# The Pool engine's wait for the scan input `u` in the Mamba phase, with the dB·x products split between Pool and Vector

A Trainium2 kernel in raw Bass, reviewed for correctness before it was run.

## The reference

~~~python
import numpy as np
import jax
import jax.numpy as jnp
def _softmax(x, axis=-1):
    return jax.nn.softmax(x, axis=axis)
def _gelu(x):
    return jax.nn.gelu(x, approximate=True)
def _silu(x):
    return jax.nn.silu(x)
def _sigmoid(x):
    return jax.nn.sigmoid(x)
def _layernorm(x, axis=-1, eps=1e-05):
    m = jnp.mean(x, axis=axis, keepdims=True)
    v = jnp.var(x, axis=axis, keepdims=True)
    return (x - m) / jnp.sqrt(v + eps)
def _scatter_add(tgt, idx, src, axis=0):
    return tgt.at[idx].add(src)
def _segment_sum(src, seg, n):
    return jax.ops.segment_sum(src, seg, n)
kernel_name = 'mk_seq_postln_d1_jaxref_r4_b9f589'
def setup_inputs(seed: int=0):
    np.random.seed(seed)
    _w = jnp.asarray
    def _L0_attn_setup():
        import jax, jax.numpy as jnp
        import numpy as np
        DIM = 256
        D_STATE = 16
        D_CONV = 4
        EXPAND = 2
        D_INNER = EXPAND * DIM
        def _mamba_forward(x, W_in, conv_w, conv_b, W_x, W_dt, b_dt, A_log, D, W_out):
            b, seq_len, _ = x.shape
            x_and_res = x @ W_in.T
            xp, res = jnp.split(x_and_res, 2, axis=-1)
            xc = jnp.swapaxes(xp, 1, 2)
            xc = jax.lax.conv_general_dilated(xc, conv_w, window_strides=(1,), padding=[(D_CONV - 1, 0)], dimension_numbers=('NCH', 'OIH', 'NCH'), feature_group_count=D_INNER)
            xc = xc + conv_b[None, :, None]
            xc = jnp.swapaxes(xc, 1, 2)
            xc = jax.nn.silu(xc)
            ssm = xc @ W_x.T
            B = ssm[..., :D_STATE]
            C = ssm[..., D_STATE:2 * D_STATE]
            dt = ssm[..., 2 * D_STATE:]
            dt = jax.nn.softplus(dt @ W_dt.T + b_dt)
            A = -jnp.exp(A_log)
            def step(h, inp):
                xt, dt_t, B_t, C_t = inp
                A_disc = jnp.exp(A[None, None, :] * dt_t[:, :, None])
                h = A_disc * h + dt_t[:, :, None] * B_t[:, None, :] * xt[:, :, None]
                y_t = jnp.einsum('bed,bd->be', h, C_t) + D * xt
                return (h, y_t)
            h0 = jnp.zeros((b, D_INNER, D_STATE), dtype=x.dtype)
            xs = (jnp.swapaxes(xc, 0, 1), jnp.swapaxes(dt, 0, 1), jnp.swapaxes(B, 0, 1), jnp.swapaxes(C, 0, 1))
            _, ys = jax.lax.scan(step, h0, xs)
            y = jnp.swapaxes(ys, 0, 1)
            y = jax.nn.silu(y + res)
            return y @ W_out.T
        key = jax.random.key(seed)
        ks = jax.random.split(key, 9)
        b, seq = (2, 512)
        s = lambda k, shape, fan: jax.random.normal(k, shape, dtype=jnp.float32) * (1.0 / np.sqrt(fan))
        x = jax.random.normal(ks[0], (b, seq, DIM), dtype=jnp.float32)
        W_in = s(ks[1], (2 * D_INNER, DIM), DIM)
        conv_w = s(ks[2], (D_INNER, 1, D_CONV), D_CONV)
        conv_b = jnp.zeros((D_INNER,), dtype=jnp.float32)
        W_x = s(ks[3], (2 * D_STATE + 1, D_INNER), D_INNER)
        W_dt = s(ks[4], (D_INNER, 1), 1)
        b_dt = jnp.zeros((D_INNER,), dtype=jnp.float32)
        A_log = jnp.log(jnp.arange(1, D_STATE + 1, dtype=jnp.float32))
        D = jnp.ones((D_INNER,), dtype=jnp.float32)
        W_out = s(ks[5], (DIM, D_INNER), D_INNER)
        return {'x': x, 'W_in': W_in, 'conv_w': conv_w, 'conv_b': conv_b, 'W_x': W_x, 'W_dt': W_dt, 'b_dt': b_dt, 'A_log': A_log, 'D': D, 'W_out': W_out}
    _L0_attn_in = _L0_attn_setup()
    def _L0_ffn_setup():
        import jax, jax.numpy as jnp
        import numpy as np
        TOP_K = 2
        key = jax.random.key(seed)
        ks = jax.random.split(key, 5)
        B, N, C, FF, E = (2, 512, 256, 1024, 8)
        x = jax.random.normal(ks[0], (B, N, C), dtype=jnp.float32)
        router_w = jax.random.normal(ks[1], (E, C), dtype=jnp.float32) * 0.02
        lim1 = np.sqrt(6.0 / (FF + C))
        expert_w1 = jax.random.uniform(ks[2], (E, FF, C), dtype=jnp.float32, minval=-lim1, maxval=lim1)
        expert_b1 = jnp.zeros((E, FF), dtype=jnp.float32)
        expert_w2 = jax.random.uniform(ks[3], (E, C, FF), dtype=jnp.float32, minval=-lim1, maxval=lim1)
        expert_b2 = jnp.zeros((E, C), dtype=jnp.float32)
        return {'x': x, 'router_w': router_w, 'expert_w1': expert_w1, 'expert_b1': expert_b1, 'expert_w2': expert_w2, 'expert_b2': expert_b2}
    _L0_ffn_in = _L0_ffn_setup()
    _d = {'L0_attn_x': _L0_attn_in['x'], 'L0_attn_W_in': _L0_attn_in['W_in'], 'L0_attn_conv_w': _L0_attn_in['conv_w'], 'L0_attn_conv_b': _L0_attn_in['conv_b'], 'L0_attn_W_x': _L0_attn_in['W_x'], 'L0_attn_W_dt': _L0_attn_in['W_dt'], 'L0_attn_b_dt': _L0_attn_in['b_dt'], 'L0_attn_A_log': _L0_attn_in['A_log'], 'L0_attn_D': _L0_attn_in['D'], 'L0_attn_W_out': _L0_attn_in['W_out'], 'L0_ffn_router_w': _L0_ffn_in['router_w'], 'L0_ffn_expert_w1': _L0_ffn_in['expert_w1'], 'L0_ffn_expert_b1': _L0_ffn_in['expert_b1'], 'L0_ffn_expert_w2': _L0_ffn_in['expert_w2'], 'L0_ffn_expert_b2': _L0_ffn_in['expert_b2']}
    _x0 = _d['L0_attn_x']
    _d['L0_attn_x'] = jax.random.normal(jax.random.fold_in(jax.random.key(seed), 1), (4, 1024, 256), dtype=_x0.dtype)
    del _x0
    return _d
def reference(L0_attn_x, L0_attn_W_in, L0_attn_conv_w, L0_attn_conv_b, L0_attn_W_x, L0_attn_W_dt, L0_attn_b_dt, L0_attn_A_log, L0_attn_D, L0_attn_W_out, L0_ffn_router_w, L0_ffn_expert_w1, L0_ffn_expert_b1, L0_ffn_expert_w2, L0_ffn_expert_b2):
    def _L0_attn_ref(x, W_in, conv_w, conv_b, W_x, W_dt, b_dt, A_log, D, W_out):
        import jax, jax.numpy as jnp
        import numpy as np
        DIM = 256
        D_STATE = 16
        D_CONV = 4
        EXPAND = 2
        D_INNER = EXPAND * DIM
        def _mamba_forward(x, W_in, conv_w, conv_b, W_x, W_dt, b_dt, A_log, D, W_out):
            b, seq_len, _ = x.shape
            x_and_res = x @ W_in.T
            xp, res = jnp.split(x_and_res, 2, axis=-1)
            xc = jnp.swapaxes(xp, 1, 2)
            xc = jax.lax.conv_general_dilated(xc, conv_w, window_strides=(1,), padding=[(D_CONV - 1, 0)], dimension_numbers=('NCH', 'OIH', 'NCH'), feature_group_count=D_INNER)
            xc = xc + conv_b[None, :, None]
            xc = jnp.swapaxes(xc, 1, 2)
            xc = jax.nn.silu(xc)
            ssm = xc @ W_x.T
            B = ssm[..., :D_STATE]
            C = ssm[..., D_STATE:2 * D_STATE]
            dt = ssm[..., 2 * D_STATE:]
            dt = jax.nn.softplus(dt @ W_dt.T + b_dt)
            A = -jnp.exp(A_log)
            def step(h, inp):
                xt, dt_t, B_t, C_t = inp
                A_disc = jnp.exp(A[None, None, :] * dt_t[:, :, None])
                h = A_disc * h + dt_t[:, :, None] * B_t[:, None, :] * xt[:, :, None]
                y_t = jnp.einsum('bed,bd->be', h, C_t) + D * xt
                return (h, y_t)
            h0 = jnp.zeros((b, D_INNER, D_STATE), dtype=x.dtype)
            xs = (jnp.swapaxes(xc, 0, 1), jnp.swapaxes(dt, 0, 1), jnp.swapaxes(B, 0, 1), jnp.swapaxes(C, 0, 1))
            _, ys = jax.lax.scan(step, h0, xs)
            y = jnp.swapaxes(ys, 0, 1)
            y = jax.nn.silu(y + res)
            return y @ W_out.T
        return _mamba_forward(x, W_in, conv_w, conv_b, W_x, W_dt, b_dt, A_log, D, W_out)
    def _L0_ffn_ref(x, router_w, expert_w1, expert_b1, expert_w2, expert_b2):
        import jax, jax.numpy as jnp
        import numpy as np
        TOP_K = 2
        router_logits = jnp.einsum('bnc,ec->bne', x, router_w)
        router_probs = jax.nn.softmax(router_logits, axis=-1)
        expert_weights, expert_idx = jax.lax.top_k(router_probs, TOP_K)
        expert_weights = expert_weights / (expert_weights.sum(axis=-1, keepdims=True) + 1e-09)
        h = jnp.einsum('bnc,efc->bnef', x, expert_w1) + expert_b1
        h = jax.nn.gelu(h, approximate=False)
        out_all = jnp.einsum('bnef,ecf->bnec', h, expert_w2) + expert_b2
        out_k = jnp.take_along_axis(out_all, expert_idx[..., None], axis=2)
        return (out_k * expert_weights[..., None]).sum(axis=2)
    x = L0_attn_x
    x = _layernorm(x + _L0_attn_ref(x, L0_attn_W_in, L0_attn_conv_w, L0_attn_conv_b, L0_attn_W_x, L0_attn_W_dt, L0_attn_b_dt, L0_attn_A_log, L0_attn_D, L0_attn_W_out), axis=-1)
    x = _layernorm(x + _L0_ffn_ref(x, L0_ffn_router_w, L0_ffn_expert_w1, L0_ffn_expert_b1, L0_ffn_expert_w2, L0_ffn_expert_b2), axis=-1)
    return x
_drawn_inputs = setup_inputs
def setup_inputs(seed=0):
    import zlib
    import numpy as np
    out = dict(_drawn_inputs(seed))
    spreads = {'L0_attn_conv_b': (0.0, 0.1),
     'L0_attn_b_dt': (0.0, 0.1),
     'L0_attn_D': (1.0, 0.2),
     'L0_ffn_expert_b1': (0.0, 0.1),
     'L0_ffn_expert_b2': (0.0, 0.1)}
    factors = {}
    for name, (base, spread) in spreads.items():
        noise = np.random.default_rng([zlib.crc32(name.encode()), seed]).standard_normal(out[name].shape)
        drawn = base * np.exp(spread * noise) if base else spread * noise
        out[name] = jnp.asarray(drawn.astype(out[name].dtype))
    for name, factor in factors.items():
        out[name] = (out[name] * factor).astype(out[name].dtype)
    return out
~~~

## The kernel before

This version failed with a data race:

~~~text
RaceCondition: Single-core race (core 0)
READ(u) without proper synchronization with prior op WRITE(u) which is DVE instruction #32, but this READ is only synchronized with DVE instructions through #31.
Prior Instruction I-4520 : DVE TensorTensor wait:S[dt_done]>=1 out=[dt.float32@u_set:[[4096, 128], [1, 2048]]] in=[dt.float32@dt_set:[[4096, 128], [1, 2048]], dt.float32@xc_set:[[4096, 128], [1, 2048]]] op=AluOpType.mult  update:S[u_done]++1
Current Instruction I-6484 :  PL TensorTensor wait:S[carried_in]>=2 out=[dt.float32@arena_set+2053:[[24604, 128], [513, 4], [1, 512]]] in=[dt.float32@u_set:[[4096, 128], [1, 2048]], dt.float32@arena_set+22556:[[24604, 128], [0, 4], [1, 512]]] op=AluOpType.mult  update:S[dbx_pool]++1
~~~

Parts that the change does not touch are left out, as marked.

~~~python
from contextlib import ExitStack
import numpy as np
import concourse.bass as bass
from concourse import mybir
ALU = mybir.AluOpType
ACT = mybir.ActivationFunctionType
AXX = mybir.AxisListType.X
F32 = mybir.dt.float32
I32 = mybir.dt.int32
U32 = mybir.dt.uint32
F32R = mybir.dt.float32r
P = 128
SEQS, SEQ, DIM = 4, 1024, 256
INNER, STATE, TAPS = 512, 16, 4
FF, EXPERTS, TOPK = 1024, 8, 2
TOKENS = SEQS * SEQ
T = 512
BLOCKS = TOKENS // T
HALVES = SEQ // T
KC = DIM // P
EC = INNER // P
TT = T // P
ROW = DIM + 4
REGION = TOKENS + P
SLOTS = TOKENS * TOPK // P + EXPERTS - 1
TRASH = TOKENS * TOPK
EPS = 1e-5
S_RING = 4
P_RING = 3
B_RING = 3
C_RING = 2
C_LAG = 2
DA_RING = 3
PIECES, PW = 16, 256
W_LOADS = 4
W_RING = 3
Y_RING = 4
X_RING = 4
POOL_DBX = [0] + [1] * 13 + [0] + [1]
POOL_HC = [0] * STATE
def hold(eng, held):
    eng.sem_inc(held, 1)
def setup(nc, d, t):
    with ExitStack() as ctx:
        loaded = ctx.enter_context(nc.semaphore("setup_loaded"))
        pool_done = ctx.enter_context(nc.semaphore("setup_pool"))
        exp_done = ctx.enter_context(nc.semaphore("setup_exp"))
        dve_done = ctx.enter_context(nc.semaphore("setup_dve"))
# ... lines 49 to 92 left out
def mamba(nc, d, t):
    with ExitStack() as ctx:
        def sb(name, shape, dt=F32):
            return ctx.enter_context(nc.sbuf_tensor(name, shape, dt))
        def ps(name, shape):
            return ctx.enter_context(nc.psum_tensor(name, shape, F32))
        def sem(name):
            return ctx.enter_context(nc.semaphore(name))
# ... lines 101 to 143 left out
        MAX_J = TOKENS // P
# ... lines 145 to 222 left out
        block = ctx.enter_context(nc.Block())
        n_pd, n_ph = sum(POOL_DBX), sum(POOL_HC)
        def earlier(i, n, k):
            return (i, n - k) if n >= k else (i - 1, n - k + STATE)
# ... lines 227 to 230 left out
        def wait_dbx(eng, i, n):
            if not known_past(i):
                return
            if POOL_DBX[n]:
                eng.wait_ge(dbx_pool, n_pd * i + sum(POOL_DBX[:n + 1]))
            else:
                eng.wait_ge(dbx_dve, (STATE - n_pd) * i + n + 1 - sum(POOL_DBX[:n + 1]))
        def wait_hc(eng, i, n):
            if not known_past(i):
# ... lines 240 to 581 left out
        LINKS = 11
        PLACE_LINKS = 6
        @block.vector
        def _(dve):
            def step(i, half, scans, front, back, place):
# ... lines 587 to 594 left out
                    nc.vector.scalar_tensor_tensor(out=xc[:, fp, c, :], in0=src, scalar=t.conv_w[:, c, col:col + 1],
                                                   in1=xc[:, fp, c, :], op0=ALU.mult, op1=ALU.add)\
                        .then_inc(tap_done, 1)
                def step_sizes():
                    dve.wait_ge(ln_done, 2 * f + 2)
                    nc.vector.tensor_tensor(dt[:, fp], dt[:, fp], t.xp[:, :, 0:T], ALU.add).then_inc(dt_done, 1)
                    dve.wait_ge(dt_done, f + 1)
                    wait_dbx(dve, f - 2, STATE - 1)
                    nc.vector.tensor_tensor(u[:, fp], dt[:, fp], xc[:, fp], ALU.mult).then_inc(u_done, 1)
                def dbx(n):
                    wait_row(dve, b_loaded, i, n)
                    dve.wait_ge(carried_in, STATE * i + n + 1)
                    dve.wait_ge(u_done, i + 1)
                    nc.vector.tensor_tensor(scan[:, n % S_RING, :, 1:], u[:, par],
                                            b_row[:, n % B_RING:n % B_RING + 1, :].broadcast_to([P, EC, T]), ALU.mult)\
                        .then_inc(dbx_dve, 1)
                def hc(n):
                    wait_row(dve, c_loaded, i, n)
                    dve.wait_ge(scan_done, STATE * i + n + 1)
                    wait_past(dve, sum_done, STATE, *[(a, b + 1) for a, b in [slot_before(i, n, P_RING)]][0])
                    nc.vector.tensor_tensor(prod[:, n % P_RING], scan[:, n % S_RING, :, 1:],
                                            c_row[:, n % C_RING:n % C_RING + 1, :].broadcast_to([P, EC, T]), ALU.mult)\
                        .then_inc(hc_dve, 1)
                def recurrence(n):
                    dve.wait_ge(decay_done, STATE * i + n + 1)
                    dve.wait_ge(carried_in, STATE * i + n + 1)
                    wait_dbx(dve, i, n)
                    line = scan[:, n % S_RING].rearrange("p c t -> p (c t)")
                    nc.vector.tensor_tensor_scan(line, decay[:, n % DA_RING].rearrange("p c t -> p (c t)"), line,
                                                 0.0, ALU.mult, ALU.add).then_inc(scan_done, 1)
                def residual(j):
                    dve.wait_ge(outproj_done, 2 * r + j // 2 + 1)
                    if j == 0:
                        dve.wait_ge(xtok_loaded, 16 * (r + 1))
                        dve.wait_ge(x1_stored[rp], 8 * (r - rp) + 16)
                        dve.wait_ge(early_free, r + 1)
                    if j == 2:
                        dve.wait_ge(late_free, r + 1)
                    nc.vector.tensor_tensor(xrow[:, rp, j, 0:DIM], out_ps[:, j % 2, :], x_tok[:, j, :], ALU.add)\
                        .then_inc(pre_done, 1)
                def moments(j):
                    dve.wait_ge(pre_done, TT * r + j + 1)
                    nc.vector.bn_stats(stats[:, j, :], xrow[:, rp, j, 0:DIM]).then_inc(stats_done, 1)
                def variance():
                    dve.wait_ge(stats_done, TT * (r + 1))
                    wait_past(dve, x1_done, TT, r - 1, TT)
                    hold(dve, held_dve)
                    for j in range(TT):
                        last = nc.vector.bn_aggr(mv[:, j, :], stats[:, j, :])
                    last.then_inc(norm_chain, 1)
                    dve.wait_ge(norm_chain, 2 * r + 1)
                    nc.vector.tensor_scalar(var[:, TT:], mv[:, :, 0], -1.0, None, ALU.mult)
                    nc.vector.tensor_scalar(var[:, 0:TT], mv[:, :, 1], EPS, None, ALU.add).then_inc(norm_chain, 1)
                links, placed = [0], [0]
                def link(ins):
                    links[0] += 1
                    ins.then_inc(route, 1)
                    dve.wait_ge(route, LINKS * (i - 2) + links[0])
                def place_link(ins):
                    placed[0] += 1
                    ins.then_inc(place_chain, 1)
                    dve.wait_ge(place_chain, PLACE_LINKS * (i - 2) + placed[0])
                def router_shift():
                    dve.wait_ge(logit_ps_done, i - 1)
                    nc.vector.tensor_copy(logit[:].rearrange("p j e -> p (j e)"),
                                          aux_ps[:, 0:TT * EXPERTS]).then_inc(logit_done, 1)
                    dve.wait_ge(logit_done, i - 1)
                    link(nc.vector.tensor_reduce(mx[:], logit[:], AXX, ALU.max))
                    nc.vector.tensor_tensor(ex[:], logit[:], mx[:].unsqueeze(2).broadcast_to([P, TT, EXPERTS]),
                                            ALU.subtract).then_inc(shifted, 1)
                def router_top():
                    dve.wait_ge(ex_done, i - 1)
                    link(nc.vector.tensor_reduce(mx[:], ex[:], AXX, ALU.add))
                    link(nc.vector.reciprocal(mx[:], mx[:]))
                    link(nc.vector.tensor_tensor(ex[:], ex[:], mx[:].unsqueeze(2).broadcast_to([P, TT, EXPERTS]),
                                                 ALU.mult))
                    hold(dve, held_dve)
                    for j in range(TT):
                        last = nc.vector.max(top[:, j, :], ex[:, j, :])
                    link(last)
                    hold(dve, held_dve)
                    for j in range(TT):
                        last = nc.vector.max_index(idx[:, j, :], top[:, j, :], ex[:, j, :])
                    link(last)
                    link(nc.vector.scalar_tensor_tensor(out=mx[:], in0=top[:, :, 0], scalar=1e-9, in1=top[:, :, 1],
                                                        op0=ALU.add, op1=ALU.add))
                    link(nc.vector.reciprocal(mx[:], mx[:]))
                    link(nc.vector.tensor_tensor(wk[:], top[:, :, 0:TOPK],
                                                 mx[:].unsqueeze(2).broadcast_to([P, TT, TOPK]), ALU.mult))
                    link(nc.vector.tensor_copy(ek[:], idx[:, :, 0:TOPK]))
                    link(nc.vector.tensor_tensor(
                        onehot[:].rearrange("p j k e -> p (j k) e"),
                        t.iota_ef[:].unsqueeze(1).broadcast_to([P, TT * TOPK, EXPERTS]),
                        ek[:].rearrange("p j k -> p (j k)").unsqueeze(2).broadcast_to([P, TT * TOPK, EXPERTS]),
                        ALU.is_equal))
                    nc.vector.tensor_tensor(member[:, 0:TT], onehot[:, :, 0, :], onehot[:, :, 1, :], ALU.add)\
                        .then_inc(member_done, 1)
                    assert links[0] == LINKS, links
                def router_place():
                    dve.wait_ge(rank_ps_done, i - 1)
                    place_link(nc.vector.tensor_tensor(rank[:], out_ps[:, 0, 0:TT * EXPERTS].rearrange("p (j e) -> p j e",
                                                                                                e=EXPERTS),
                                                 t.base[:].unsqueeze(1).broadcast_to([P, TT, EXPERTS]), ALU.add))
                    nc.vector.tensor_tensor(t.base[:], t.base[:], out_ps[:, 0, TT * EXPERTS:(TT + 1) * EXPERTS],
                                            ALU.add).then_inc(rank_read, 1)
                    for k in range(TOPK):
                        place_link(nc.vector.tensor_tensor(onehot[:, :, k, :], onehot[:, :, k, :], rank[:], ALU.mult))
                    place_link(nc.vector.tensor_reduce(rk[:], onehot[:], AXX, ALU.add))
                    place_link(nc.vector.scalar_tensor_tensor(out=rk[:], in0=ek[:], scalar=float(REGION), in1=rk[:],
                                                        op0=ALU.mult, op1=ALU.add))
                    nc.vector.tensor_copy(pos[:, par], rk[:])
                    nc.vector.tensor_copy(xrow[:, par, :, DIM:DIM + 2], wk[:, :, 0:1].broadcast_to([P, TT, 2]))
                    nc.vector.tensor_copy(xrow[:, par, :, DIM + 2], wk[:, :, 1])
                    dve.wait_ge(rank_read, i - 1)
                    place_link(nc.vector.tensor_copy(xrow[:, par, :, DIM + 3], t.token2[:]))
                    nc.vector.tensor_copy(xrow[:, par, :, DIM + 1], ek[:, :, 0])
                    nc.vector.tensor_scalar(t.token2[:], t.token2[:], float(TOPK * T), None, ALU.add)\
                        .then_inc(pos_done, 1)
                    dve.wait_ge(pos_done, i - 1)
                    assert placed[0] == PLACE_LINKS, placed
                for n in range(STATE):
                    if scans:
                        if not POOL_DBX[n]:
                            dbx(n)
                        recurrence(n)
                        if n >= 1 and not POOL_HC[n - 1]:
                            hc(n - 1)
                    if place and n == 3:
                        router_shift()
                    if front:
                        if 4 <= n <= 7:
                            for k in range(1, TAPS):
                                tap(n - 4, k)
                    if back and (n == 5 or n == 9):
                        for j in range(2) if n == 5 else range(2, TT):
                            residual(j)
                        for j in range(2) if n == 5 else range(2, TT):
                            moments(j)
                    if place and n == 8:
                        router_top()
                    if back:
                        if n == 10:
                            variance()
                    if place and n == 13:
                        router_place()
                    if front and n == 14:
                        step_sizes()
                if scans and not POOL_HC[STATE - 1]:
                    hc(STATE - 1)
            def tables():
                links = [0]
                def link(ins):
                    links[0] += 1
                    ins.then_inc(chain, 1)
                    dve.wait_ge(chain, links[0])
                dve.wait_ge(made, 4)
                dve.wait_ge(sum_done, STATE * BLOCKS)
                link(nc.vector.tensor_copy(tail_f[:], tail_i[:]))
                link(nc.vector.memset(tail_row[:], 0.0))
                link(nc.vector.memset(tail_row[:, DIM + 1:DIM + 2], -1.0))
                link(nc.vector.tensor_copy(tail_row[:, DIM + 3:DIM + 4], pad_i[:]))
                link(nc.vector.tensor_tensor(tail_f[:], tail_f[:], t.base[:], ALU.add))
                nc.vector.tensor_copy(t.tail_at[:], tail_f[:]).then_inc(tails_known, 1)
                link(nc.vector.tensor_copy(thresholds[:], thresholds_i[:]))
                link(nc.vector.tensor_copy(t.slot_f[:], slot_i[:]))
                link(nc.vector.tensor_tensor(over[:], t.base[:].unsqueeze(2).broadcast_to([P, EXPERTS, MAX_J]),
                                             thresholds[:].unsqueeze(1).broadcast_to([P, EXPERTS, MAX_J]), ALU.is_gt))
                link(nc.vector.tensor_reduce(n_slots[:], over[:], AXX, ALU.add))
                link(nc.vector.tensor_tensor_scan(ends[:], t.ones[:, 0:EXPERTS], n_slots[:], 0.0, ALU.mult, ALU.add))
                link(nc.vector.tensor_tensor(passed[:], t.slot_f[:].unsqueeze(2).broadcast_to([P, SLOTS, EXPERTS]),
                                             ends[:].unsqueeze(1).broadcast_to([P, SLOTS, EXPERTS]), ALU.is_ge))
                link(nc.vector.tensor_reduce(t.slot_e[:], passed[:], AXX, ALU.add))
                link(nc.vector.tensor_tensor(passed[:], passed[:],
                                             n_slots[:].unsqueeze(1).broadcast_to([P, SLOTS, EXPERTS]), ALU.mult))
                link(nc.vector.tensor_reduce(slot_start[:], passed[:], AXX, ALU.add))
                link(nc.vector.tensor_scalar(slot_valid[:], t.slot_e[:], float(EXPERTS), None, ALU.is_lt))
                link(nc.vector.tensor_tensor(slot_start[:], t.slot_f[:], slot_start[:], ALU.subtract))
                link(nc.vector.tensor_scalar(slot_start[:], slot_start[:], float(P), None, ALU.mult))
                link(nc.vector.scalar_tensor_tensor(out=slot_start[:], in0=t.slot_e[:], scalar=float(REGION),
                                                    in1=slot_start[:], op0=ALU.mult, op1=ALU.add))
                link(nc.vector.tensor_tensor(slot_start[:], slot_start[:], slot_valid[:], ALU.mult))
                link(nc.vector.tensor_scalar(t.slot_e[:], t.slot_e[:], float(EXPERTS - 1), None, ALU.min))
                link(nc.vector.tensor_scalar(slot_valid[:], slot_valid[:], -float(EXPERTS * REGION),
                                             float(EXPERTS * REGION), ALU.mult, ALU.add))
                link(nc.vector.tensor_tensor(slot_start[:], slot_start[:], slot_valid[:], ALU.add))
                link(nc.vector.tensor_scalar(t.slot_f[:], t.slot_f[:], float(P), None, ALU.mult))
                link(nc.vector.tensor_copy(t.slot_ei[:], t.slot_e[:]))
                link(nc.vector.tensor_scalar(t.ends_i[:], ends[:], 1.0, None, ALU.add))
                link(nc.vector.tensor_copy(t.slot_row[:], slot_start[:]))
            nc.vector.memset(member[:, TT, :], 0.0)
            for k in range(DA_RING):
                nc.vector.memset(decay[:, k, :, 0:1], 0.0).then_inc(cut_done, 1)
            dve.wait_ge(cut_done, DA_RING)
            steps(dve, step)
            tables()
        @block.gpsimd
        def _(pool):
            def step(i, half, scans, front, back, place):
                f, r, par, rp = i + 1, i - 1, half, 1 - half
                def dbx(n):
                    if n == 0:
                        pool.wait_ge(u_done, i + 1)
                    wait_row(pool, b_loaded, i, n)
                    pool.wait_ge(carried_in, STATE * i + n + 1)
                    nc.gpsimd.tensor_tensor(scan[:, n % S_RING, :, 1:], u[:, par],
                                            b_row[:, n % B_RING:n % B_RING + 1, :].broadcast_to([P, EC, T]), ALU.mult)\
                        .then_inc(dbx_pool, 1)
                def hc(n):
                    wait_row(pool, c_loaded, i, n)
                    pool.wait_ge(scan_done, STATE * i + n + 1)
                    wait_past(pool, sum_done, STATE, *[(a, b + 1) for a, b in [slot_before(i, n, P_RING)]][0])
                    nc.gpsimd.tensor_tensor(prod[:, n % P_RING], scan[:, n % S_RING, :, 1:],
                                            c_row[:, n % C_RING:n % C_RING + 1, :].broadcast_to([P, EC, T]), ALU.mult)\
                        .then_inc(hc_pool, 1)
                def rstds():
                    pool.wait_ge(norm_chain, 2 * r + 2)
                    nc.gpsimd.tensor_tensor(rstd[:], var[:, 0:TT], t.minus_half[:], ALU.pow).then_inc(rstd_done, 1)
                    pool.wait_ge(rstd_done, 2 * r + 1)
                    nc.gpsimd.tensor_tensor(shift[:], var[:, TT:], rstd[:], ALU.mult).then_inc(rstd_done, 1)
                def low_part(a, n):
                    pool.wait_ge(high_done, PIECES * a + n + 1)
                    nc.gpsimd.tensor_tensor(parts[:, n % 2, 1].bitcast(F32R), raw[:, n % 2], parts[:, n % 2, 0],
                                            ALU.subtract).then_inc(low_done, 1)
                def send_rows(b, k, j):
                    if j == 0:
                        pool.wait_ge(pos_done, b + 1)
                        pool.wait_ge(x1_done, TT * (b + 1))
                        hold(pool, held_pool)
                    for c in range(TOPK):
                        pool.indirect_dma_start(
                            out=d.rows, out_offset=bass.IndirectOffsetOnAxis(ap=pos[:, k, j, c:c + 1], axis=0),
                            in_=xrow[:, k, j, :], in_offset=None)\
                            .then_inc((early_sent if j < TT // 2 else late_sent)[k], 16)
                def sent(sems, free):
                    pool.wait_ge(sems[rp], 4 * TT * TOPK * (i - 3 - rp) + 8 * TT * TOPK)
                    pool.sem_inc(free, 1)
                if isinstance(i, int) and i == BLOCKS + 1:
                    pool.wait_ge(sum_done, STATE * BLOCKS)
                    for out, pattern, base, channel in ((thresholds_i, [[P, MAX_J]], 0, 0), (slot_i, [[1, SLOTS]], 0, 0),
                                                        (tail_i, [[REGION, EXPERTS]], 0, 0), (pad_i, [[0, 1]], TRASH - 1, 1)):
                        nc.gpsimd.iota(out, pattern=pattern, base=base, channel_multiplier=channel).then_inc(made, 1)
                for n in range(STATE):
                    if scans:
                        if POOL_DBX[n]:
                            dbx(n)
                        if n >= 1 and POOL_HC[n - 1]:
                            hc(n - 1)
                    if (scans and n >= 1) or (n == 0 and back):
                        low_part(*earlier(i, n, 1))
                    if not isinstance(i, int) or i >= 3:
                        if n == 2:
                            sent(early_sent, early_free)
                        if n == 5:
                            send_rows(i - 3, rp, 2)
                        if n == 6:
                            send_rows(i - 3, rp, 3)
                        if n == 7:
                            sent(late_sent, late_free)
                    if back and n == 12:
                        rstds()
                    if place and n >= 14:
                        send_rows(i - 2, par, n - 14)
                if scans and POOL_HC[STATE - 1]:
                    hc(STATE - 1)
            pool.sem_inc(early_free, 2)
            pool.sem_inc(late_free, 2)
            steps(pool, step)
            for j in range(2, TT):
                for c in range(TOPK):
                    pool.indirect_dma_start(
                        out=d.rows, out_offset=bass.IndirectOffsetOnAxis(ap=pos[:, 1, j, c:c + 1], axis=0),
                        in_=xrow[:, 1, j, :], in_offset=None).then_inc(late_sent[1], 16)
            for k in range(2):
                pool.wait_ge(early_sent[k], 8 * TT * TOPK * BLOCKS // 2)
                pool.wait_ge(late_sent[k], 8 * TT * TOPK * BLOCKS // 2)
def experts(nc, d, t):
    with ExitStack() as ctx:
        def sb(name, shape, dt=F32):
            return ctx.enter_context(nc.sbuf_tensor(name, shape, dt))
        def ps(name, shape):
            return ctx.enter_context(nc.psum_tensor(name, shape, F32))
        def sem(name):
            return ctx.enter_context(nc.semaphore(name))
        b1 = sb("b1", [P, EXPERTS, FF])
        b2 = sb("b2", [P, EXPERTS, DIM])
        FC = FF // P
        tags = sb("tags", [P, Y_RING, 6])
        dest = sb("dest", [P, Y_RING], U32)
        xg = sb("xg", [P, X_RING, ROW])
        xg_t = sb("xg_t", [P, 2, 2, KC, P], F32R)
        h = sb("h", [P, FF])
        h_t = sb("h_t", [P, FC, P])
        h_parts = sb("h_parts", [P, 2, FC, P], F32R)
        y = sb("y", [P, Y_RING, DIM])
        xt_ps = ps("xt_ps", [P, T])
        h_ps = ps("h_ps", [P, 2, T])
        ht_ps = ps("ht_ps", [P, FC, P])
        y_ps2 = ps("y_ps2", [P, 2, T])
        w_r = t.w.bitcast(F32R)
        w_loaded = [sem(f"w_loaded{e}") for e in range(EXPERTS)]
        w_ready = sem("w_ready")
        x_loaded = [sem(f"x_loaded{k}") for k in range(X_RING)]
        xt_done = sem("xt_done")
        x_high = sem("x_high")
        x_low = sem("x_low")
        h_ps_done = sem("h_ps_done")
        h_done = sem("h_done")
        ht_ps_done = sem("ht_ps_done")
        gelu_done = sem("gelu_done")
        h_high = sem("h_high")
        h_low = sem("h_low")
        y_ps_done = sem("y_ps_done")
        y_biased = sem("y_biased")
        y_done = sem("y_done")
        tag_chain = sem("tag_chain")
        y_sent = [sem(f"y_sent{k}") for k in range(Y_RING)]
        y_free = sem("y_free")
        x1_loaded = sem("x1_loaded")
        held_sp, held_pool = sem("held_sp2"), sem("held_pool2")
        block = ctx.enter_context(nc.Block())
        HALF = FF // 2
        PRODUCTS = ((0, 0), (0, 1), (1, 0))
        def wait_x(eng, s, k):
            eng.wait_ge(x_loaded[k], (16 // X_RING) * (s - k) + 16)
        @block.sync
        def _(sp):
            def load_expert(e):
                sp.dma_start(b1[:, e], d.b1[e].partition_broadcast(P)).then_inc(w_loaded[e], 16)
                sp.dma_start(b2[:, e], d.b2[e].partition_broadcast(P)).then_inc(w_loaded[e], 16)
                loads = W_LOADS if e > 0 else 0
                for m in range(loads):
                    lo, hi = m * PIECES // W_LOADS, (m + 1) * PIECES // W_LOADS
                    sp.wait_ge(w_loaded[e], 16 * (m + 2))
                    sp.dma_start(t.w[:, e % W_RING, lo:hi].rearrange("p q h n -> p q (h n)"),
                                 d.parts[e, lo:hi].rearrange("q p h n -> p q (h n)")).then_inc(w_loaded[e], 16)
                sp.wait_ge(w_loaded[e], 16 * (loads + 2))
                sp.sem_inc(w_ready, 1)
            load_expert(0)
            for k in range(X_RING):
                sp.wait_ge(x_loaded[k], 16)
            for e in range(1, W_RING):
                load_expert(e)
            for b in range(BLOCKS):
                sp.dma_start(t.x1[:, b], d.x1[b]).then_inc(x1_loaded, 16)
                sp.wait_ge(x1_loaded, 16 * (b + 1))
            for e in range(W_RING, EXPERTS):
                end = sp.value_load(t.ends_i[0:1, e - W_RING:e - W_RING + 1], min_val=1, max_val=SLOTS + 1)
                sp.wait_ge(y_ps_done, end)
                hold(sp, held_sp)
                load_expert(e)
        @block.gpsimd
        def _(pool):
            pool.sem_inc(y_free, Y_RING)
            def load_x(s, k):
                if not isinstance(s, int) or s >= X_RING:
                    pool.wait_ge(xt_done, s - (X_RING - 1))
                    pool.wait_ge(tag_chain, 4 * (s - X_RING) + 4)
                    hold(pool, held_pool)
                row = pool.value_load(t.slot_row[0:1, bass.ds(s, 1)], min_val=0, max_val=EXPERTS * REGION)
                pool.dma_start(xg[:, k], d.rows[bass.ds(row, P), :]).then_inc(x_loaded[k], 16)
            for s in range(X_RING):
                load_x(s, s)
            def send(s, k):
                if not isinstance(s, int) or s >= Y_RING:
                    pool.wait_ge(y_sent[k], (16 // Y_RING) * (s - k))
                    pool.sem_inc(y_free, 1)
                pool.wait_ge(y_done, s + 1)
                hold(pool, held_pool)
                pool.indirect_dma_start(out=d.y, out_offset=bass.IndirectOffsetOnAxis(ap=dest[:, k:k + 1], axis=0),
                                        in_=y[:, k, :], in_offset=None).then_inc(y_sent[k], 16)
            for s in range(X_RING):
                send(s, s % Y_RING)
                load_x(s + X_RING, s)
            with nc.Fori(1, SLOTS // X_RING - 1, engines=(pool.engine,), hint_back_edge=True) as q:
                for m in range(X_RING):
                    send(X_RING * q + m, m % Y_RING)
                    load_x(X_RING * q + (m + X_RING), m)
            for s in range(X_RING * (SLOTS // X_RING - 1), SLOTS):
                send(s, s % Y_RING)
                if s + X_RING < SLOTS:
                    load_x(s + X_RING, s % X_RING)
            for k in range(Y_RING):
                pool.wait_ge(y_sent[k], 16 * len(range(k, SLOTS, Y_RING)))
        @block.scalar
        def _(act):
            def read_xt(s, k):
                act.wait_ge(xt_done, s + 1)
                if not isinstance(s, int) or s >= 2:
                    act.wait_ge(h_ps_done, 2 * (s - 1))
                nc.scalar.copy(xg_t[:, k, 0].rearrange("p k q -> p (k q)"), xt_ps[:, 0:KC * P]).then_inc(x_high, 1)
            def gelu(s):
                for g in range(2):
                    act.wait_ge(ht_ps_done, 2 * s + g + 1)
                    if g == 0 and (not isinstance(s, int) or s >= 1):
                        act.wait_ge(y_ps_done, s + 1)
                    lo, hi = g * FC // 2, (g + 1) * FC // 2
                    nc.scalar.activation(h_t[:, lo:hi, :], ht_ps[:, lo:hi, :], ACT.Gelu).then_inc(gelu_done, 1)
                    act.wait_ge(gelu_done, 2 * s + g + 1)
                    nc.scalar.copy(h_parts[:, 0, lo:hi, :], h_t[:, lo:hi, :]).then_inc(h_high, 1)
            read_xt(0, 0)
            read_xt(1, 1)
# ... lines 996 to 1150 left out
def combine(nc, d, t):
    with ExitStack() as ctx:
        G = 2
        N = TOKENS // P // G
        B = 8
        ye = ctx.enter_context(nc.sbuf_tensor("c_y", [P, B, G, TOPK, DIM], F32))
        o = ctx.enter_context(nc.sbuf_tensor("c_o", [P, B, G, DIM], F32))
        stats = ctx.enter_context(nc.sbuf_tensor("c_stats", [P, G, 6], F32))
        mv = ctx.enter_context(nc.sbuf_tensor("c_mv", [P, G, 2], F32))
        var = ctx.enter_context(nc.sbuf_tensor("c_var", [P, B, 2, G], F32))
        rstd = ctx.enter_context(nc.sbuf_tensor("c_rstd", [P, B, 2, G], F32))
        sem = lambda name: ctx.enter_context(nc.semaphore(name))
# ... lines 1163 to 1235 left out
def build(nc, d):
    assert EXPERTS == BLOCKS and PIECES == STATE and PW == DIM
    d.bc = nc.dram_tensor("bc_rows", [BLOCKS, 2 * STATE, T], F32, kind="Internal").ap()
    d.parts = nc.dram_tensor("weight_parts", [EXPERTS, PIECES, P, 2, PW], F32, kind="Internal").ap()
    d.x1 = nc.dram_tensor("x1_rows", [BLOCKS, P, TT, DIM], F32, kind="Internal").ap()
    d.rows = nc.dram_tensor("expert_rows", [EXPERTS * REGION + P, ROW], F32, kind="Internal").ap()
    d.y = nc.dram_tensor("expert_out", [TRASH + SLOTS * P, DIM], F32, kind="Internal").ap()
    t = Names()
    with ExitStack() as ctx:
        def sb(name, shape, dt=F32):
            return ctx.enter_context(nc.sbuf_tensor(name, shape, dt))
# ... lines 1247 to 1265 left out
        with ExitStack() as phase:
            def sb(name, shape, dt=F32):
                return phase.enter_context(nc.sbuf_tensor(name, shape, dt))
# ... lines 1269 to 1285 left out
        t.x1 = ctx.enter_context(nc.sbuf_tensor("x1", [P, BLOCKS, TT, DIM], F32))
        experts(nc, d, t)
        combine(nc, d, t)
def kernel(L0_attn_x, L0_attn_W_in, L0_attn_conv_w, L0_attn_conv_b, L0_attn_W_x, L0_attn_W_dt, L0_attn_b_dt,
# ... lines 1290 to 1323 left out
    d.x_t = nc.dram_tensor("in_x_t", arrays["in_x_t"].shape, F32, kind="ExternalInput").ap()
    d.x_tok = nc.dram_tensor("in_x_tok", arrays["in_x_tok"].shape, F32, kind="ExternalInput").ap()
    d.w_in = nc.dram_tensor("in_w_in", arrays["in_w_in"].shape, F32, kind="ExternalInput").ap()
    d.conv_w = nc.dram_tensor("in_conv_w", arrays["in_conv_w"].shape, F32, kind="ExternalInput").ap()
    d.conv_b = nc.dram_tensor("in_conv_b", arrays["in_conv_b"].shape, F32, kind="ExternalInput").ap()
    d.w_x = nc.dram_tensor("in_w_x", arrays["in_w_x"].shape, F32, kind="ExternalInput").ap()
    d.w_dt = nc.dram_tensor("in_w_dt", arrays["in_w_dt"].shape, F32, kind="ExternalInput").ap()
    d.dt_col = nc.dram_tensor("in_dt_col", arrays["in_dt_col"].shape, F32, kind="ExternalInput").ap()
    d.b_dt = nc.dram_tensor("in_b_dt", arrays["in_b_dt"].shape, F32, kind="ExternalInput").ap()
    d.a_log = nc.dram_tensor("in_a_log", arrays["in_a_log"].shape, F32, kind="ExternalInput").ap()
    d.d_skip = nc.dram_tensor("in_d_skip", arrays["in_d_skip"].shape, F32, kind="ExternalInput").ap()
    d.w_out = nc.dram_tensor("in_w_out", arrays["in_w_out"].shape, F32, kind="ExternalInput").ap()
    d.router = nc.dram_tensor("in_router", arrays["in_router"].shape, F32, kind="ExternalInput").ap()
    d.pieces = nc.dram_tensor("in_pieces", arrays["in_pieces"].shape, F32, kind="ExternalInput").ap()
    d.b1 = nc.dram_tensor("in_b1", arrays["in_b1"].shape, F32, kind="ExternalInput").ap()
    d.b2 = nc.dram_tensor("in_b2", arrays["in_b2"].shape, F32, kind="ExternalInput").ap()
    d.out = nc.dram_tensor("out_0", (TOKENS, DIM), F32, kind="ExternalOutput").ap()
# ... lines 1341 to 1344 left out
~~~

## The change

Each of the 16 state rows needs a product of `u` (dt times the convolved input) with a broadcast B row, written into the scan ring ahead of the recurrence. `POOL_DBX` splits these products between Pool and Vector: Vector takes rows 0 and 14, Pool takes the rest. The change attaches Pool's wait on `u_done` to the first row that Pool computes in each step, derived from `POOL_DBX`. Pool's later rows of the step then follow that wait in program order.

~~~diff
--- before.py
+++ after.py
@@ -791,9 +791,9 @@
         def _(pool):
             def step(i, half, scans, front, back, place):
                 f, r, par, rp = i + 1, i - 1, half, 1 - half
                 def dbx(n):
-                    if n == 0:
+                    if n == POOL_DBX.index(1):
                         pool.wait_ge(u_done, i + 1)
                     wait_row(pool, b_loaded, i, n)
                     pool.wait_ge(carried_in, STATE * i + n + 1)
                     nc.gpsimd.tensor_tensor(scan[:, n % S_RING, :, 1:], u[:, par],
~~~

## The check

The check is the build for the chip, then a run in the instruction-level simulator with its race detector on. The run must end, and the outputs must be finite and agree with the reference within bounds. The ways it can end:

A. it passes
B. a data race: two accesses to the same memory (SBUF, PSUM or DRAM) that nothing orders, a PSUM bank conflict among them
C. a semaphore race: a wait that different increments can meet, or an increment or clear that is not ordered with a wait and can change what the wait sees
D. deadlock or hang: instructions wait on each other for ever, whether the build finds the cycle, the simulator stops, or the run times out
E. NaN or inf turns up in an output or on the way
F. wrong values: finite, but they differ from the reference by more than the check allows
G. a read of memory that was never written or still holds another tile's data, or an access out of bounds
H. the build refuses the kernel: no space, an operand or instruction that the hardware rules do not allow, or a check of the builder such as low-precision accumulation
I. the chip stops the program with an error

## The review, before the run

**RAW on `u`.** Vector writes it in `step_sizes`, with `.then_inc(u_done, 1)` once per block. Block `f` is written during step `f - 1`, so block `i` is complete at `u_done >= i + 1`.
- Pool reads `u[:, par]` in rows 1 to 13 and row 15.
- The old guard `n == 0` was dead, because `POOL_DBX[0]` is 0 and Pool's `dbx(0)` is never called. The reported read is at `arena_set+2053` = 4·513 + 1, which is slot 1, row 1 of step 0.
- `POOL_DBX.index(1)` is 1, so the wait now sits directly before that instruction. Rows 2 to 13 and 15 follow it on the same engine.
- The loop passes through the same Python body, so every later `i` gets its own wait.
- Vector's rows 0 and 14 wait on `u_done` themselves.

**WAR on `u`.** `u[:, fp]` is rewritten after `wait_dbx(dve, f - 2, STATE - 1)`. Row 15 belongs to Pool, so this waits for `dbx_pool >= 14(f-2) + 14`, which is every Pool read of that parity. Vector's own reads at rows 0 and 14 were awaited in `recurrence`. Safe.

**Product counts.** `n_pd` = 14.
- Pool: row 1 gives 14i + 1 and row 15 gives 14i + 14.
- Vector: row 0 gives 2i + 1 and row 14 gives 2i + 15 − 13 = 2i + 2.
- Both match two Vector and fourteen Pool increments per step. Each semaphore has one incrementing engine, so no other increment can meet a wait.

**Scan ring.** Slot `n % 4` is refilled after `carried_in >= 16i + n + 1` on both engines. `recurrence(n)` waits for decay, carry and the matching product. `hc(n)` waits for `scan_done`. Since 16 is a multiple of 4, the slots line up across steps. The ACT side that gates `carried_in` on `hc(n-4)` is not shown, and the edit leaves it alone.

**B ring.** 16 is not a multiple of 3, so slot 0 holds row 15 and then row 0 of the next step. The earlier readers to wait for are row 15 (Pool), 13 (Pool) and 14 (Vector) for next-step rows 0, 1 and 2, and row 0 (Vector) for row 3. `wait_dbx` picks the right semaphore for each. The loader is hidden; `slot_before`, used for `prod`, suggests that the wrap is handled. This place deserves the least trust: the earlier race stopped the run at step 0, so later steps with this split were not exercised by that run.

**Deadlock.** Pool's row 1 of step `i` waits for Vector's row 14 work of step `i - 1`. That work needs only Pool's row 15 of step `i - 2`, `ln_done` and Vector's own past. Pool's `send_rows` at row 14 waits for `pos_done` from `router_place`, which Vector issues at row 13. Vector's row 0 product needs the carry and the B row, which its recurrence depends on anyway. No cycle is visible.

**Other Pool work.** `low_part`, `rstds`, `send_rows` and `sent` each wait on their own producers. None visibly borrowed its ordering from the moved wait: in the version before, that wait was never emitted.

**Build, shapes and numerics.** The edit adds one semaphore wait per step and no storage. Operands, dtypes and arithmetic are unchanged. The version before reached the simulator, so the build handled everything else. The wait's `i + 1` expression has the same form as other waits in the loop. No uninitialised read is introduced, since `u` is now read only after it is written.

The remaining risk is a second ordering fault in a hidden part, such as the B-row loader or the ACT carry, that the first report masked.

Chances: A 80%, B 9%, C 1%, D 4%, E 1%, F 3%, G 1%, H 1%, I 0%.

Forecast: A

## The result

The version passed the check.

## Why

The two versions differ in one condition, and their results differ: the version before stopped on a race over `u`, and this one ran to the end with the race detector on. That pair settles the cause.

**The missing wait.** Pool's `dbx(n)` is called only under `if POOL_DBX[n]:`. With `POOL_DBX = [0] + [1] * 13 + [0] + [1]`, row 0 belongs to Vector, so the old test `if n == 0:` was never true and Pool issued no wait on `u_done` at all. The reported read carries `wait:S[carried_in]>=2`, which is `STATE * i + n + 1` for step 0, row 1. Its output offset 2053 = 4·513 + 1 fits slot 1 of the scan ring. It is Pool's first product.

**Why it now holds.** `POOL_DBX.index(1)` is 1, so `pool.wait_ge(u_done, i + 1)` stands directly in front of that product. Rows 2 to 13 and 15 follow it on Pool. Vector raises `u_done` once per block, on the multiply that writes `u`: block `f` is written in step `f - 1`, so `i + 1` means that block `i` is complete. Vector's own rows 0 and 14 carry `dve.wait_ge(u_done, i + 1)` each.

**Slips that would have broken it.** By the code, a wait for `i` in place of `i + 1` would ask for 0 in step 0, pass at once and leave the same read unordered. `POOL_DBX.index(0)` would be 0, and the wait would vanish again. Putting it at row 15 would leave rows 1 to 13 unguarded.

**Rewriting `u`.** `wait_dbx(dve, f - 2, STATE - 1)` asks for `dbx_pool` at 14(f − 2) + 14, all Pool reads of the block two back. Vector has also waited for each of those products in `recurrence`, one step earlier.

**Counts.** Fourteen increments of `dbx_pool` and two of `dbx_dve` per step match the sums in `wait_dbx`. Each semaphore has one incrementing engine.

**No new deadlock.** In Vector's order, `step_sizes` of step i − 1 stands at row 14, before `recurrence(15)` of that step. By the lines shown, up to there Vector needs Pool's products only through row 13 of step i − 1. In Pool's order all of those come before row 1 of step i, where the new wait stands. The run ended, which agrees.

**Not settled.** The B-row loader, the carry on the scalar engine and the body of `known_past` are left out above. The detector reported no fault over the memory that they touch in this run, which does not say by which lines it is ordered. Whether later steps of the version before would also have raced is not known, since the detector stopped at the first report.

## On a chip

The ordering rests on an increment attached to the producing Vector instruction, which the Trainium skill's page "PSUM — Partial Sum Buffer" says fires on completion. The page "SBUF — State Buffer" says that a Vector instruction with two SBUF inputs and a Pool instruction that reads SBUF exclude each other on a shared port, so giving Pool 14 of the 16 products may cost time on a chip. No chip run or timing is shown.

## The review in hindsight

The forecast was right. The deciding step was testing the guard against the table: "The old guard `n == 0` was dead, because `POOL_DBX[0]` is 0 and Pool's `dbx(0)` is never called." The review then tied the reported read to row 1 of step 0 by its offset, and the new guard's value showed that the wait lands in front of the very instruction that raced. The offset alone gives slot 1, which rows 5, 9 and 13 share; the report's `wait:S[carried_in]>=2` singles out row 1 of step 0.

One sentence in the deadlock paragraph leaves a dependency unstated. It says that Vector's row 14 work "needs only Pool's row 15 of step `i - 2`, `ln_done` and Vector's own past". Vector's own past includes `recurrence(13)` of step `i - 1`, which waits for Pool's row 13 of that same step. Those products precede Pool's row 1 of step `i`, so the conclusion stands, but the dependency should have been counted out.

The place it named as least trusted, the B ring with 16 rows over 3 slots, gave no fault in this run. The loader's lines are left out above, so keeping some chance for it was sound.

## What to carry to other kernels

When work is split between engines by a table, check every guard of the form "on the first row" against that table: a guard inside a function that is called for only some rows can be dead code, and its wait disappears without any build error. Derive the guard from the same table as the call. After moving a wait, recount its value for the first trip, and check that the producer's engine does not, before it produces, wait for work that the waiting engine does only after the wait.
